# A change to a kernel

A Trainium2 kernel in Tile for eight cores. Each change is traced through the code before it is run; then its result is given, and at the end why.

## The reference

~~~python
import numpy as np
import jax
import jax.numpy as jnp
def _softmax(x, axis=-1):
    return jax.nn.softmax(x, axis=axis)
def _gelu(x):
    return jax.nn.gelu(x, approximate=True)
def _silu(x):
    return jax.nn.silu(x)
def _sigmoid(x):
    return jax.nn.sigmoid(x)
def _layernorm(x, axis=-1, eps=1e-05):
    m = jnp.mean(x, axis=axis, keepdims=True)
    v = jnp.var(x, axis=axis, keepdims=True)
    return (x - m) / jnp.sqrt(v + eps)
def _scatter_add(tgt, idx, src, axis=0):
    return tgt.at[idx].add(src)
def _segment_sum(src, seg, n):
    return jax.ops.segment_sum(src, seg, n)
kernel_name = 'mk_adaln_d1_jaxref_r8_ed8d82'
def setup_float32(seed: int=0):
    np.random.seed(seed)
    _w = jnp.asarray
    def _L0_attn_setup():
        import math
        import jax, jax.numpy as jnp
        import numpy as np
        B, T, E, H = (2, 256, 256, 16)
        D = E // H
        def _alibi_slopes(n):
            start = 2.0 ** (-2.0 ** (-(math.log2(n) - 3)))
            return np.array([start * start ** i for i in range(n)], dtype=np.float32)
        key = jax.random.key(0)
        ks = jax.random.split(key, 5)
        w_scale = 0.02
        return {'x': jax.random.normal(ks[0], (B, T, E), dtype=jnp.float32), 'Wq': jax.random.normal(ks[1], (E, E), dtype=jnp.float32) * w_scale, 'bq': jnp.zeros((E,), jnp.float32), 'Wk': jax.random.normal(ks[2], (E, E), dtype=jnp.float32) * w_scale, 'bk': jnp.zeros((E,), jnp.float32), 'Wv': jax.random.normal(ks[3], (E, E), dtype=jnp.float32) * w_scale, 'bv': jnp.zeros((E,), jnp.float32), 'Wo': jax.random.normal(ks[4], (E, E), dtype=jnp.float32) * w_scale, 'bo': jnp.zeros((E,), jnp.float32), 'slopes': jnp.asarray(_alibi_slopes(H))}
    _L0_attn_in = _L0_attn_setup()
    def _L0_ffn_setup():
        import jax, jax.numpy as jnp
        import numpy as np
        TOP_K = 4
        NUM_EXPERTS = 16
        key = jax.random.key(0)
        ks = jax.random.split(key, 6)
        B, S, H, I, E = (2, 128, 256, 224, NUM_EXPERTS)
        return {'x': jax.random.normal(ks[0], (B, S, H), dtype=jnp.float32), 'router_w': jax.random.normal(ks[1], (E, H), dtype=jnp.float32) * 0.02, 'expert_bias': jnp.zeros((E,), dtype=jnp.float32), 'gate_proj': jax.random.normal(ks[2], (E, H, I), dtype=jnp.float32) * 0.02, 'up_proj': jax.random.normal(ks[3], (E, H, I), dtype=jnp.float32) * 0.02, 'down_proj': jax.random.normal(ks[4], (E, I, H), dtype=jnp.float32) * 0.02}
    _L0_ffn_in = _L0_ffn_setup()
    _L0_c = _w((lambda *s: np.random.randn(*s).astype(np.float32) * 0.05)(1, 256))
    _L0_wmod = _w((lambda *s: np.random.randn(*s).astype(np.float32) * 0.05)(256, 6 * 256) * 256 ** (-0.5))
    _d = {'L0_attn_x': _L0_attn_in['x'], 'L0_attn_Wq': _L0_attn_in['Wq'], 'L0_attn_bq': _L0_attn_in['bq'], 'L0_attn_Wk': _L0_attn_in['Wk'], 'L0_attn_bk': _L0_attn_in['bk'], 'L0_attn_Wv': _L0_attn_in['Wv'], 'L0_attn_bv': _L0_attn_in['bv'], 'L0_attn_Wo': _L0_attn_in['Wo'], 'L0_attn_bo': _L0_attn_in['bo'], 'L0_attn_slopes': _L0_attn_in['slopes'], 'L0_ffn_router_w': _L0_ffn_in['router_w'], 'L0_ffn_expert_bias': _L0_ffn_in['expert_bias'], 'L0_ffn_gate_proj': _L0_ffn_in['gate_proj'], 'L0_ffn_up_proj': _L0_ffn_in['up_proj'], 'L0_ffn_down_proj': _L0_ffn_in['down_proj'], 'L0_c': _L0_c, 'L0_wmod': _L0_wmod}
    _x0 = _d['L0_attn_x']
    _d['L0_attn_x'] = jax.random.normal(jax.random.fold_in(jax.random.key(0), 1), (1, 1024, 256), dtype=_x0.dtype)
    del _x0
    return _d
def reference_float32(L0_attn_x, L0_attn_Wq, L0_attn_bq, L0_attn_Wk, L0_attn_bk, L0_attn_Wv, L0_attn_bv, L0_attn_Wo, L0_attn_bo, L0_attn_slopes, L0_ffn_router_w, L0_ffn_expert_bias, L0_ffn_gate_proj, L0_ffn_up_proj, L0_ffn_down_proj, L0_c, L0_wmod):
    def _L0_attn_ref(x, Wq, bq, Wk, bk, Wv, bv, Wo, bo, slopes):
        import math
        import jax, jax.numpy as jnp
        import numpy as np
        B, T, E, H = (2, 256, 256, 16)
        D = E // H
        def _alibi_slopes(n):
            start = 2.0 ** (-2.0 ** (-(math.log2(n) - 3)))
            return np.array([start * start ** i for i in range(n)], dtype=np.float32)
        b, t, e = x.shape
        h, d = (H, e // H)
        scaling = d ** (-0.5)
        q = (jnp.einsum('bte,fe->btf', x, Wq) + bq) * scaling
        k = jnp.einsum('bte,fe->btf', x, Wk) + bk
        v = jnp.einsum('bte,fe->btf', x, Wv) + bv
        q = q.reshape(b, t, h, d)
        k = k.reshape(b, t, h, d)
        v = v.reshape(b, t, h, d)
        scores = jnp.einsum('bihd,bjhd->bhij', q, k)
        pos = jnp.arange(t)
        alibi = -jnp.abs(pos[None, :] - pos[:, None]).astype(scores.dtype)
        scores = scores + slopes[:, None, None] * alibi
        probs = jax.nn.softmax(scores.astype(jnp.float32), axis=-1).astype(scores.dtype)
        out = jnp.einsum('bhij,bjhd->bihd', probs, v).reshape(b, t, e)
        return jnp.einsum('bte,fe->btf', out, Wo) + bo
    def _L0_ffn_ref(x, router_w, expert_bias, gate_proj, up_proj, down_proj):
        import jax, jax.numpy as jnp
        import numpy as np
        TOP_K = 4
        NUM_EXPERTS = 16
        logits = jnp.einsum('bsh,eh->bse', x, router_w) + expert_bias
        scores = jax.nn.softmax(logits, axis=-1)
        top_w, top_idx = jax.lax.top_k(scores, TOP_K)
        top_w = top_w / jnp.sum(top_w, axis=-1, keepdims=True)
        g = jnp.einsum('bsh,khe->bske', x, gate_proj)
        u = jnp.einsum('bsh,khe->bske', x, up_proj)
        act = jax.nn.silu(g) * u
        out = jnp.einsum('bske,keh->bskh', act, down_proj)
        sel = jnp.take_along_axis(out, top_idx[..., None], axis=2)
        return jnp.sum(sel * top_w[..., None], axis=2)
    x = L0_attn_x
    mod = (_silu(L0_c) @ L0_wmod).reshape(L0_c.shape[0], 6, 1, -1)
    sa, ca, ga, sb, cb, gb = (mod[:, 0], mod[:, 1], mod[:, 2], mod[:, 3], mod[:, 4], mod[:, 5])
    ga = (2 * (ga >= 0) - 1) * jnp.maximum(jnp.abs(ga), 0.25)
    gb = (2 * (gb >= 0) - 1) * jnp.maximum(jnp.abs(gb), 0.25)
    h = _layernorm(x, axis=-1) * (1 + ca) + sa
    x = x + ga * _L0_attn_ref(h, L0_attn_Wq, L0_attn_bq, L0_attn_Wk, L0_attn_bk, L0_attn_Wv, L0_attn_bv, L0_attn_Wo, L0_attn_bo, L0_attn_slopes)
    h = _layernorm(x, axis=-1) * (1 + cb) + sb
    x = x + gb * _L0_ffn_ref(h, L0_ffn_router_w, L0_ffn_expert_bias, L0_ffn_gate_proj, L0_ffn_up_proj, L0_ffn_down_proj)
    return x
_drawn_inputs = setup_float32
def setup_float32(seed=0):
    import zlib
    import numpy as np
    out = dict(_drawn_inputs(seed))
    spreads = {'L0_attn_bq': (0.0, 0.8),
     'L0_attn_bk': (0.0, 0.8),
     'L0_attn_bv': (0.0, 0.8),
     'L0_attn_bo': (0.0, 0.331),
     'L0_ffn_expert_bias': (0.0, 0.8)}
    factors = {'L0_attn_Wq': 8.0,
     'L0_attn_Wk': 8.0,
     'L0_attn_Wv': 8.0,
     'L0_attn_Wo': 6.051,
     'L0_attn_slopes': 8.0,
     'L0_ffn_router_w': 8.0,
     'L0_ffn_gate_proj': 8.0,
     'L0_ffn_up_proj': 8.0,
     'L0_ffn_down_proj': 8.0}
    for name, (base, spread) in spreads.items():
        noise = np.random.default_rng([zlib.crc32(name.encode()), seed]).standard_normal(out[name].shape)
        drawn = base * np.exp(spread * noise) if base else spread * noise
        out[name] = jnp.asarray(drawn.astype(out[name].dtype))
    for name, factor in factors.items():
        out[name] = (out[name] * factor).astype(out[name].dtype)
    return out
def setup_inputs():
    return {k: jnp.asarray(v).astype(jnp.bfloat16) for k, v in setup_float32(0).items()}
def reference(**inputs):
    out = reference_float32(**{k: v.astype(jnp.float32) for k, v in inputs.items()})
    return jax.tree.map(lambda v: v.astype(jnp.bfloat16), out)
~~~

## The kernel

This version passes the check below.

~~~python
import contextlib
import numpy as np
import concourse.bass as bass
from concourse import mybir
from concourse.replica_groups import get_cc_xor_peer_info
BF = mybir.dt.bfloat16
F32 = mybir.dt.float32
HF = mybir.dt.float16
ACT = mybir.ActivationFunctionType
ALU = mybir.AluOpType
SHIFT = 50.0
Z_LO, Z_HI = 1e-30, 1e33
def input_shard_spec():
    return {}
def _tables():
    p = np.arange(128)
    ident = np.eye(128, dtype=np.float32)
    negabs = -np.abs(p[:, None] - p[None, :]).astype(np.float32)
    d = p % 32
    mq = np.zeros((128, 128), np.float32)
    mq[d < 16] = 1.0
    mq[d == 16] = -4.0 * np.arange(128)
    mq[(d == 17) | (d == 18)] = 4.0
    mq[d == 19] = -4.0 * SHIFT
    gm = np.zeros((128, 128), np.float32)
    cs = np.zeros((128, 4), np.float32)
    for h in range(16):
        gm[h, (h % 4) * 32:(h % 4) * 32 + 32] = 1.0
        cs[h, h // 4] = 1.0
    cst = np.concatenate([ident, gm, cs, negabs, mq], axis=1).astype(np.float16)
    mk = np.zeros((8, 128, 8, 128), np.float32)
    lo = np.arange(128, dtype=np.float32)
    for pid in range(8):
        for k in range(8):
            jb = (pid + k) % 8
            s = float(np.sign(pid - jb))
            mk[pid, d < 16, k, :] = 1.0
            mk[pid, d == 16, k, :] = s
            mk[pid, d == 17, k, :] = s * (jb - pid) * 128.0
            mk[pid, d == 18, k, :] = s * lo
            mk[pid, d == 19, k, :] = 1.0
    return cst, mk.reshape(8 * 128, 1024).astype(np.float16)
def kernel(tc, ins, outs):
    nc = tc.nc
    out = outs[0]
    V, S, G, T = nc.vector, nc.scalar, nc.gpsimd, nc.tensor
    x = ins["L0_attn_x"]
    cst_np, mk_np = _tables()
    cst_d = nc.inline_tensor(cst_np, name="cst_tab")
    mk_d = nc.inline_tensor(mk_np, name="mk_tab")
    es = contextlib.ExitStack()
    sb = es.enter_context(tc.sbuf_pool(name="sb", bufs=1))
    pp = es.enter_context(tc.psum_pool(name="pp", bufs=1))
    Sb = [pp.tile([128, 2, 512], F32, name=f"S{i}") for i in range(2)]
    Ob = [pp.tile([128, 512], F32, name=f"O{i}") for i in range(2)]
    Pj = [pp.tile([128, 512], F32, name=f"J{i}")[:] for i in range(2)]
    rot = {"j": 0, "s": 0, "p": 0}
    def nxt(key, lst):
        rot[key] += 1
        return lst[rot[key] % len(lst)]
    def st(shape, dt, name):
        return sb.tile(shape, dt, name=name)
    xt = [st([128, 256], BF, f"xt{k}") for k in range(8)]
    ccol = st([128, 2], BF, "ccol")
    wm = st([128, 2, 1536], BF, "wm")
    cst = st([128, 516], HF, "cst")
    mk = st([128, 1024], HF, "mk")
    wqn = st([128, 2, 256], BF, "wqn")
    wkn = st([128, 2, 256], BF, "wkn")
    wvn = st([128, 2, 256], BF, "wvn")
    won = st([128, 2, 256], BF, "won")
    gk = st([16, 2, 32], BF, "gk")
    slbc = st([128, 16], BF, "slbc")
    ebbc = st([128, 16], BF, "ebbc")
    bvb = st([128, 2], BF, "bvb")
    bvc = st([128, 2], F32, "bvc")
    boc = st([128, 2], BF, "boc")
    rwn = st([16, 256], BF, "rwn")
    wgu = st([128, 16, 2, 2, 224], BF, "wgu")
    wdn = st([128, 28, 256], BF, "wdn")
    junk = st([128, 512], HF, "junk")
    es.enter_context(tc.manual_schedule(engines={mybir.EngineType.PE, mybir.EngineType.Activation,
                                                 mybir.EngineType.DVE, mybir.EngineType.SP,
                                                 mybir.EngineType.Pool}))
    S.preload_act_table_set("natural_log_exp_and_others")
    V.memset(gk[:], 0.0)
    V.memset(gk[:, 0, 17:20], 1.0)
    V.memset(gk[:, 1, 16:20], 1.0)
    V.memset(junk[:], 0.0)
    WkT = st([128, 2, 16, 32], BF, "WkT")
    WqT = st([128, 2, 16, 32], BF, "WqT")
    QBD = st([128, 4, 4, 128], HF, "QBD")
    Va = st([128, 8, 16, 17], HF, "Va")
    eps = st([128, 1], F32, "eps")
    V.memset(eps[:], 1e-5)
    V.memset(WkT[:], 0.0)
    V.memset(WqT[:], 0.0)
    V.memset(QBD[:], 0.0)
    V.memset(Va[:, :, :, 16:17], 1.0)
    wm_d = ins["L0_wmod"][:, :].rearrange("(p k) f -> p k f", k=2)
    def wn(ap):
        return ap.rearrange("(m p) e -> p m e", p=128)
    nc.sync.dma_start(out=ccol[:], in_=ins["L0_c"][0, :].rearrange("(p k) -> p k", k=2))
    wm_d = ins["L0_wmod"][:, :].rearrange("(p k) f -> p k f", k=2)
    def wn(ap):
        return ap.rearrange("(m p) e -> p m e", p=128)
    nc.scalar.dma_start(out=cst[:], in_=cst_d[:, :])
    nc.scalar.dma_start(out=wkn[:], in_=wn(ins["L0_attn_Wk"][:, :]))
    nc.scalar.dma_start(out=wqn[:], in_=wn(ins["L0_attn_Wq"][:, :]))
    nc.scalar.dma_start(out=wvn[:], in_=wn(ins["L0_attn_Wv"][:, :]))
    pid_s = nc.sync.partition_id()
    def ldx(k):
        off = ((pid_s + k) % 8) * 128
        nc.sync.dma_start(out=xt[k][:], in_=x[0, bass.ds(off, 128), :])
    ldx(0)
    ldx(1)
    nc.sync.dma_start(out=wm[:, :, 0:512], in_=wm_d[:, :, 0:512])
    nc.sync.dma_start(out=mk[:], in_=mk_d[bass.ds(pid_s * 128, 128), :])
    for k in range(2, 8):
        ldx(k)
    nc.sync.dma_start(out=wm[:, :, 512:1536], in_=wm_d[:, :, 512:1536])
    nc.sync.dma_start(out=won[:], in_=wn(ins["L0_attn_Wo"][:, :]))
    nc.sync.dma_start(out=rwn[:], in_=ins["L0_ffn_router_w"][:, :])
    with nc.allow_non_contiguous_dma("small bias vectors"):
        sl = ins["L0_attn_slopes"][:]
        G.dma_start(out=gk[:, 0, 16:17], in_=sl.rearrange("(h o) -> h o", o=1))
        G.dma_start(out=gk[:, 0, 0:16], in_=ins["L0_attn_bk"][:].rearrange("(h d) -> h d", d=16))
        G.dma_start(out=gk[:, 1, 0:16], in_=ins["L0_attn_bq"][:].rearrange("(h d) -> h d", d=16))
        G.dma_start(out=slbc[:], in_=sl.partition_broadcast(128))
    gp, up, dp = ins["L0_ffn_gate_proj"], ins["L0_ffn_up_proj"], ins["L0_ffn_down_proj"]
    dpf = dp[:, :, :].rearrange("e i h -> (e i) h").rearrange("(c p) h -> p c h", p=128)
    for g in range(4):
        es4 = slice(4 * g, 4 * g + 4)
        nc.sync.dma_start(out=wgu[:, es4, 0], in_=gp[es4].rearrange("e (p k) i -> p e k i", k=2))
        nc.sync.dma_start(out=wgu[:, es4, 1], in_=up[es4].rearrange("e (p k) i -> p e k i", k=2))
        nc.sync.dma_start(out=wdn[:, 7 * g:7 * g + 7], in_=dpf[:, 7 * g:7 * g + 7])
    ident = cst[:, 0:128]
    gmk = cst[0:16, 128:256]
    csl = cst[0:16, 256:260]
    negabs = cst[:, 260:388]
    mq = cst[:, 388:516]
    def warm(n, cols=512, bank=None):
        for _ in range(n):
            T.matmul((Sb[0][:, 0] if bank is None else bank)[:, 0:cols], lhsT=junk[:, 0:128], rhs=junk[:, 0:cols], start=True, stop=True)
    identb_t = st([128, 128], BF, "identb")
    mv = st([128, 8, 2], F32, "mv")
    rstd = st([128, 8], F32, "rstd")
    xh = [st([128, 2, 256], HF, f"xh{c}") for c in range(4)]
    hT = [st([128, 2, 256], HF, f"hT{c}") for c in range(4)]
    KT = [st([128, 4, 256], HF, f"KT{c}") for c in range(4)]
    Mq4 = st([128, 4, 128], HF, "Mq4")
    bst = [st([128, 6], F32, f"bst{i}") for i in range(4)]
    def ln_stats(k):
        V.bn_stats(out=bst[k % 4][:], in_=xt[k][:])
        V.bn_aggr(out=mv[:, k], in_=bst[k % 4][:])
    def ln_rstd(a, b):
        S.activation(out=rstd[:, a:b], in_=mv[:, a:b, 1], func=ACT.Ln, bias=eps[:])
        S.activation(out=rstd[:, a:b], in_=rstd[:, a:b], func=ACT.Exp, scale=-0.5)
    def ln_norm(k, eng=None):
        (eng or V).tensor_scalar(out=xh[k // 2][:, k % 2], in0=xt[k][:], scalar1=mv[:, k, 0:1],
                        scalar2=rstd[:, k:k + 1], op0=ALU.subtract, op1=ALU.mult)
    ce = st([128, 2], F32, "ce")
    sc = st([128, 2], F32, "sc")
    shl = st([128, 2, 2], BF, "shl")
    mod = st([128, 12], F32, "mod")
    mhl = st([128, 12, 2], F32, "mhl")
    wmv = wm[:].rearrange("p k (s u) -> p k s u", u=256)
    def modpart(lo, hi):
        mp = nxt("j", Pj)[:, 0:24].rearrange("p (a b) -> p a b", b=2)
        for ch in range(lo, hi):
            s, h = ch // 2, ch % 2
            for k in range(2):
                if s in (3, 4):
                    lw = wmv[:, k, s].rearrange("p (q two) -> p two q", two=2)[:, h]
                else:
                    lw = wmv[:, k, s, h * 128:(h + 1) * 128]
                T.matmul(mp[:, ch, :], lhsT=lw, rhs=shl[:, k, :], start=(ch == lo and k == 0),
                         stop=(ch == hi - 1 and k == 1), skip_group_check=True)
        V.tensor_copy(out=mhl[:, lo:hi], in_=mp[:, lo:hi])
        V.tensor_tensor(out=mod[:, lo:hi], in0=mhl[:, lo:hi, 0], in1=mhl[:, lo:hi, 1], op=ALU.add)
    def wtrans(src, dt=BF, bank=None):
        ps = (nxt("j", Pj) if bank is None else bank).bitcast(dt)[:, 0:512].rearrange("p (k m f) -> p k m f", k=2, m=2)
        for kk in range(2):
            for m in range(2):
                T.transpose(ps[:, kk, m, :], src[:, m, kk * 128:(kk + 1) * 128],
                            identb_t[:] if dt == BF else ident)
        return ps
    def padview(ps):
        return ps.rearrange("p k m (h d) -> p k (m h) d", d=16)
    gl = st([16, 2, 4, 32], HF, "gl")
    acol = st([128, 2, 4], F32, "acol")
    def fr_trans(c, split=False):
        ps = nxt("j", Pj).bitcast(HF)[:, 0:512].rearrange("p (k t) -> p k t", k=2)
        for kk in range(2):
            for b in range(2):
                T.transpose(ps[:, kk, b * 128:(b + 1) * 128], xh[c][:, b, kk * 128:(kk + 1) * 128], ident)
        for kk in range(2):
            if split and kk == 1:
                S.activation(out=hT[c][:, kk], in_=ps[:, kk], func=ACT.Identity, bias=mod[:, kk:kk + 1],
                             scale=mod[:, 2 + kk:3 + kk])
            else:
                V.tensor_scalar(out=hT[c][:, kk], in0=ps[:, kk], scalar1=mod[:, 2 + kk:3 + kk],
                                scalar2=mod[:, kk:kk + 1], op0=ALU.mult, op1=ALU.add)
    WkTf = WkT[:].rearrange("p k h d -> p k (h d)")
    WqTf = WqT[:].rearrange("p k h d -> p k (h d)")
    WvT = st([128, 2, 256], BF, "WvT")
    def fr_k_mm(c, half):
        ps = nxt("j", Pj).rearrange("p (a t) -> p a t", a=2)
        for c2 in range(2):
            cc = 2 * half + c2
            for kk in range(2):
                T.matmul(ps[:, c2], lhsT=WkTf[:, kk, cc * 128:(cc + 1) * 128], rhs=hT[c][:, kk],
                         start=(kk == 0), stop=(kk == 1))
        return ps
    def fr_k_ev(c, half, ps):
        for c2 in range(2):
            cc = 2 * half + c2
            V.scalar_tensor_tensor(out=KT[c][:, cc], in0=mk[:, c * 256:(c + 1) * 256],
                                   scalar=acol[:, 0, cc:cc + 1], in1=ps[:, c2], op0=ALU.mult, op1=ALU.add)
    def fr_k(c, half):
        fr_k_ev(c, half, fr_k_mm(c, half))
    qps = Ob[0][:].rearrange("p (a t) -> p a t", a=4)
    def fr_q_mm(half):
        for cc in range(2 * half, 2 * half + 2):
            T.matmul(qps[:, cc], lhsT=ident, rhs=Mq4[:, cc], start=True, stop=False)
            for kk in range(2):
                T.matmul(qps[:, cc], lhsT=WqTf[:, kk, cc * 128:(cc + 1) * 128], rhs=hT[0][:, kk, 0:128],
                         start=False, stop=(kk == 1))
    def fr_q_ev(half, r, eng):
        h2_ = slice(2 * half, 2 * half + 2)
        rs = slice(32 * r, 32 * r + 32)
        if eng is V:
            V.tensor_scalar(out=QBD[rs, h2_, r], in0=qps[rs, h2_], scalar1=0.25, scalar2=None, op0=ALU.mult)
        else:
            S.activation(out=QBD[rs, h2_, r], in_=qps[rs, h2_], func=ACT.Copy, scale=0.25)
    def fr_v(c):
        ps = nxt("j", Pj).rearrange("p (a t) -> p a t", a=2)
        for b in range(2):
            for kk in range(2):
                T.matmul(ps[:, b], lhsT=hT[c][:, kk, b * 128:(b + 1) * 128], rhs=WvT[:, kk],
                         start=(kk == 0), stop=(kk == 1))
        dst, src = Va[:, 2 * c:2 * c + 2, :, 0:16], ps.rearrange("p b (h d) -> p b h d", d=16)
        if c == 0:
            S.activation(out=dst, in_=src, func=ACT.Copy)
        else:
            V.tensor_copy(out=dst, in_=src)
    slI = st([128, 4, 4, 128], HF, "slI")
    slv = slbc[:].rearrange("p (c r) -> p c r", r=4)
    for c in range(4):
        G.tensor_tensor(out=slI[:, c], in0=ident.unsqueeze(1).broadcast_to([128, 4, 128]),
                        in1=slv[:, c].unsqueeze(2).broadcast_to([128, 4, 128]), op=ALU.mult)
    with nc.allow_non_contiguous_dma("small bias vectors"):
        G.dma_start(out=bvb[:], in_=ins["L0_attn_bv"][:].rearrange("(k p) -> p k", p=128))
        G.dma_start(out=boc[:], in_=ins["L0_attn_bo"][:].rearrange("(k p) -> p k", p=128))
        G.dma_start(out=ebbc[:], in_=ins["L0_ffn_expert_bias"][:].partition_broadcast(128))
    land = st([128, 8, 256], BF, "land")
    warm(5)
    V.tensor_copy(out=identb_t[:], in_=ident)
    S.activation(out=ce[:], in_=ccol[:], func=ACT.Exp, scale=-1.0)
    psk = wtrans(wkn)
    S.activation(out=WkT[:, :, :, 0:16], in_=padview(psk), func=ACT.Copy)
    V.tensor_scalar(out=ce[:], in0=ce[:], scalar1=1.0, scalar2=None, op0=ALU.add)
    V.reciprocal(out=ce[:], in_=ce[:])
    V.tensor_tensor(out=sc[:], in0=ce[:], in1=ccol[:], op=ALU.mult)
    V.tensor_copy(out=shl[:, :, 0], in_=sc[:])
    V.tensor_tensor(out=shl[:, :, 1], in0=sc[:], in1=shl[:, :, 0], op=ALU.subtract)
    V.tensor_copy(out=gk[:, 1, 17:19], in_=gk[:, 0, 16:17].broadcast_to([16, 2]))
    for q in range(2):
        V.tensor_tensor(out=gl[:, q], in0=gk[:, q].unsqueeze(1).broadcast_to([16, 4, 32]),
                        in1=gmk.rearrange("p (r d) -> p r d", d=32), op=ALU.mult)
    warm(1)
    psq = wtrans(wqn, bank=Sb[1][:, 0])
    S.activation(out=WqT[:, :, :, 0:16], in_=padview(psq), func=ACT.Copy)
    psv = wtrans(wvn, bank=Ob[1][:])
    S.activation(out=WvT[:].rearrange("p k f -> p (k f)"), in_=psv.rearrange("p k m f -> p (k m f)"),
                 func=ACT.Copy)
    aps = nxt("j", Pj)[:, 0:8].rearrange("p (q c) -> p q c", q=2)
    for q in range(2):
        T.matmul(aps[:, q], lhsT=gl[:, q].rearrange("p r d -> p (r d)"), rhs=csl, start=(q == 0),
                 stop=(q == 1), skip_group_check=True)
    ln_stats(0)
    V.tensor_copy(out=acol[:], in_=aps)
    ln_stats(1)
    ln_rstd(0, 2)
    for cc in range(4):
        V.tensor_scalar(out=Mq4[:, cc], in0=mq, scalar1=acol[:, 1, cc:cc + 1], scalar2=None, op0=ALU.mult)
    warm(2)
    modpart(0, 4)
    V.tensor_scalar(out=mod[:, 2:4], in0=mod[:, 2:4], scalar1=1.0, scalar2=None, op0=ALU.add)
    ln_norm(0)
    ln_norm(1)
    warm(3)
    fr_trans(0, True)
    warm(2)
    fr_q_mm(0)
    kp0 = fr_k_mm(0, 0)
    fr_q_mm(1)
    kp1 = fr_k_mm(0, 1)
    ln_stats(2)
    ln_stats(3)
    for r in range(4):
        fr_q_ev(0, r, S)
    ln_rstd(2, 4)
    fr_k_ev(0, 0, kp0)
    fr_q_ev(1, 0, V)
    fr_q_ev(1, 1, V)
    fr_k_ev(0, 1, kp1)
    warm(2)
    def qrest():
        fr_q_ev(1, 2, S)
        fr_q_ev(1, 3, S)
        ln_norm(2)
        ln_norm(3)
    def st47():
        for k in range(4, 8):
            ln_stats(k)
    def rs47():
        ln_rstd(4, 8)
        for k in range(4, 8):
            ln_norm(k, G)
        G.memset(land[:], 0.0)
    Pt = [st([128, 2, 4, 128], BF, f"P{i}") for i in range(4)]
    oh = [Ob[i][:, 0:136].rearrange("p (h d) -> p h d", d=17) for i in range(2)]
    def s_mm(b, hh):
        ps = nxt("s", Sb)
        c, off = b // 2, (b % 2) * 128
        for c2 in range(2):
            cc = 2 * hh + c2
            if b == 0:
                T.matmul(ps[:, c2], lhsT=negabs, rhs=slI[:, cc], start=True, stop=False)
            T.matmul(ps[:, c2], lhsT=KT[c][:, cc, off:off + 128], rhs=QBD[:, cc], start=(b != 0), stop=True)
        P = nxt("p", Pt)
        S.activation(out=P[:].rearrange("p a r q -> p a (r q)"), in_=ps[:], func=ACT.Exp)
        return P
    def pv_mm(b, hh, P, first, last):
        for c2 in range(2):
            for r in range(4):
                h = 4 * (2 * hh + c2) + r
                T.matmul(oh[hh][:, h % 8], lhsT=P[:, c2, r], rhs=Va[:, b, h],
                         start=first and c2 == 0 and r == 0, stop=last and c2 == 1 and r == 3,
                         skip_group_check=True)
    def attention(order, work):
        slots = [(b, hh) for b in order for hh in range(2)]
        pend = []
        n = 0
        for i, (b, hh) in enumerate(slots):
            P = s_mm(b, hh)
            pend.append((b, hh, P))
            for f in work[i] if i < len(work) else []:
                f()
            if len(pend) > 1:
                pv_mm(*pend.pop(0), first=n < 2, last=n >= 14)
                n += 1
        half_norm(0)
        pv_mm(*pend.pop(0), first=False, last=True)
        half_done(0)
        half_norm(1)
        half_done(1)
    sg = st([128, 2, 2], F32, "sg")
    ga = st([128, 2, 2], F32, "ga")
    wos = st([128, 2, 256], HF, "wos")
    WoT = st([128, 2, 256], HF, "WoT")
    gab = st([128, 2, 2], BF, "gab")
    xres = st([128, 256], F32, "xres")
    gbb = st([128, 256], F32, "gbb")
    rwT = st([128, 2, 16], BF, "rwT")
    ebh = st([128, 16], F32, "ebh")
    def prep1():
        modpart(4, 12)
        V.tensor_scalar(out=mod[:, 8:10], in0=mod[:, 8:10], scalar1=1.0, scalar2=None, op0=ALU.add)
        gv = mod[:].rearrange("p (a s k) -> p a s k", a=2, s=3)[:, :, 2]
        V.tensor_scalar(out=sg[:], in0=gv, scalar1=0.0, scalar2=2.0, op0=ALU.is_ge, op1=ALU.mult)
        V.tensor_scalar(out=sg[:], in0=sg[:], scalar1=-1.0, scalar2=None, op0=ALU.add)
        V.tensor_tensor(out=ga[:], in0=gv, in1=sg[:], op=ALU.mult)
        V.scalar_tensor_tensor(out=ga[:], in0=ga[:], scalar=0.25, in1=sg[:], op0=ALU.max, op1=ALU.mult)
        for m in range(2):
            V.tensor_scalar(out=wos[:, m], in0=won[:, m], scalar1=ga[:, 0, m:m + 1], scalar2=None,
                            op0=ALU.mult)
        V.tensor_tensor(out=gab[:, 0], in0=ga[:, 0], in1=boc[:], op=ALU.mult)
        V.tensor_copy(out=gab[:, 1], in_=ga[:, 1])
        V.tensor_copy(out=bvc[:], in_=bvb[:])
        V.tensor_scalar(out=ebh[:], in0=ebbc[:], scalar1=0.5, scalar2=None, op0=ALU.mult)
    def prep2():
        ps = wtrans(wos, HF)
        V.tensor_copy(out=WoT[:].rearrange("p k f -> p (k f)"), in_=ps.rearrange("p k m f -> p (k m f)"))
    def prep3():
        bps = nxt("j", Pj).rearrange("p (q m f) -> p q m f", q=2, m=2)
        for q in range(2):
            for m in range(2):
                T.matmul(bps[:, q, m], lhsT=gab[:, q, m:m + 1].broadcast_to([128, 128]), rhs=ident,
                         start=True, stop=True)
        V.tensor_tensor(out=xres[:], in0=bps[:, 0].rearrange("p m f -> p (m f)"), in1=xt[0][:], op=ALU.add)
        V.tensor_copy(out=gbb[:], in_=bps[:, 1].rearrange("p m f -> p (m f)"))
        rps = nxt("j", Pj).bitcast(BF)[:, 0:32].rearrange("p (k e) -> p k e", k=2)
        rwv = rwn[:].rearrange("e (p k) -> e k p", k=2)
        for k in range(2):
            T.transpose(rps[:, k], rwv[:, k], identb_t[0:16, 0:16])
        V.tensor_scalar(out=rwT[:], in0=rps, scalar1=0.5, scalar2=None, op0=ALU.mult)
    work = [[qrest, lambda: fr_v(0)], [lambda: fr_trans(1), st47], [lambda: fr_k(1, 0), rs47], [lambda: fr_k(1, 1)],
            [lambda: fr_v(1)],
            [lambda: fr_trans(2), prep1], [lambda: fr_k(2, 0)], [lambda: fr_k(2, 1)], [lambda: fr_v(2)],
            [lambda: fr_trans(3), prep2], [lambda: fr_k(3, 0)], [lambda: fr_k(3, 1)], [lambda: fr_v(3)], [prep3]]
    rz = st([128, 16], F32, "rz")
    an = st([128, 16, 16], HF, "an")
    aT = st([128, 2, 128], HF, "aT")
    x2 = st([128, 256], F32, "x2")
    bs2 = st([128, 6], F32, "bs2")
    mv2 = st([128, 2], F32, "mv2")
    rs2 = st([128, 1], F32, "rs2")
    x2h = st([128, 256], HF, "x2h")
    h2 = st([128, 2, 128], HF, "h2")
    lg = st([128, 16], F32, "lg")
    t8 = st([128, 8], F32, "t8")
    nb = st([128, 1], F32, "nb")
    zr = st([128, 16], F32, "zr")
    th = st([128, 16], F32, "th")
    dn = st([128, 16], F32, "dn")
    ex = st([128, 16], F32, "ex")
    wt = st([128, 16], F32, "wt")
    sm = st([128, 1], F32, "sm")
    xps_l = []
    def half_norm(i):
        hs = slice(8 * i, 8 * i + 8)
        V.reciprocal(out=rz[:, hs], in_=oh[i][:, :, 16])
        V.tensor_tensor(out=an[:, hs], in0=oh[i][:, :, 0:16],
                        in1=rz[:, hs].unsqueeze(2).broadcast_to([128, 8, 16]), op=ALU.mult)
    def half_done(i):
        hs = slice(8 * i, 8 * i + 8)
        tps = Pj[0].bitcast(HF)[:, 0:128]
        T.transpose(tps, an[:, hs].rearrange("p h d -> p (h d)"), ident)
        V.tensor_scalar(out=aT[:, i], in0=tps, scalar1=bvc[:, i:i + 1], scalar2=None, op0=ALU.add)
        warm(1)
        T.matmul(Pj[1][:, 0:256], lhsT=aT[:, i], rhs=WoT[:, i], start=(i == 0), stop=(i == 1))
    def chain():
        V.tensor_tensor(out=x2[:], in0=Pj[1][:, 0:256], in1=xres[:], op=ALU.add)
        V.bn_stats(out=bs2[:], in_=x2[:])
        V.bn_aggr(out=mv2[:], in_=bs2[:])
        S.activation(out=rs2[:], in_=mv2[:, 1:2], func=ACT.Ln, bias=eps[:])
        S.activation(out=rs2[:], in_=rs2[:], func=ACT.Exp, scale=-0.5)
        S.preload_act_table(ACT.Silu)
        V.tensor_scalar(out=x2h[:], in0=x2[:], scalar1=mv2[:, 0:1], scalar2=rs2[:], op0=ALU.subtract,
                        op1=ALU.mult)
        warm(6)
        hps = [Pj[k].bitcast(HF)[:, 0:128] for k in range(2)]
        x2v = x2h[:].rearrange("p (q k) -> p k q", k=2)
        for k in range(2):
            T.transpose(hps[k], x2v[:, k], ident)
        V.tensor_scalar(out=h2[:, 0], in0=hps[0], scalar1=mod[:, 8:9], scalar2=mod[:, 6:7], op0=ALU.mult,
                        op1=ALU.add)
        S.activation(out=h2[:, 1], in_=hps[1], func=ACT.Identity, bias=mod[:, 7:8], scale=mod[:, 9:10])
    def router():
        warm(1)
        lps = Ob[1][:, 0:16]
        for k in range(2):
            T.matmul(lps, lhsT=h2[:, k], rhs=rwT[:, k], start=(k == 0), stop=(k == 1))
        V.tensor_tensor(out=lg[:], in0=lps, in1=ebh[:], op=ALU.add)
        V.max(out=t8[:], in_=lg[:])
        S.activation(out=th[:], in_=lg[:], func=ACT.Tanh, bias=t8[:, 0:1], scale=-1.0)
        V.memset(t8[:, 4:8], 3.0e38)
        V.match_replace(out=zr[:], in_to_replace=t8[:], in_values=lg[:], imm_value=-3.0e38)
        V.tensor_scalar(out=dn[:], in0=th[:], scalar1=1.0, scalar2=None, op0=ALU.add)
        V.reciprocal(out=dn[:], in_=dn[:])
        V.scalar_tensor_tensor(out=ex[:], in0=th[:], scalar=-1.0, in1=dn[:], op0=ALU.add, op1=ALU.mult)
        V.scalar_tensor_tensor(out=wt[:], in0=zr[:], scalar=-3.0e38, in1=ex[:], op0=ALU.is_equal,
                               op1=ALU.mult, accum_out=sm[:])
    act = st([128, 16 * 224], BF, "act")
    actT = st([128, 28, 128], BF, "actT")
    silb = [st([128, 2, 224], BF, f"sil{i}") for i in range(3)]
    fps = Ob[0][:, 0:256]
    def gu_mm(pr, ps):
        for e2 in range(2):
            for k in range(2):
                T.matmul(ps[e2][:, 0:448], lhsT=h2[:, k], rhs=wgu[:, 2 * pr + e2, :, k, :],
                         start=(k == 0), stop=(k == 1))
    def gu_act(pr, ps):
        sl_ = silb[pr % 3]
        if len(ps) == 3:
            S.activation(out=sl_[:], in_=ps[2][:, :, 0:224], func=ACT.Silu)
        else:
            for e2 in range(2):
                S.activation(out=sl_[:, e2], in_=ps[e2][:, 0:224], func=ACT.Silu)
        for e2 in range(2):
            e = 2 * pr + e2
            V.scalar_tensor_tensor(out=act[:, e * 224:(e + 1) * 224], in0=ps[e2][:, 224:448],
                                   scalar=wt[:, e:e + 1], in1=sl_[:, e2], op0=ALU.mult, op1=ALU.mult)
    tb = [Ob[1][:], Pj[0], Pj[1]]
    def tr(i):
        g, half = divmod(i, 2)
        c0, n = (7 * g, 3) if half == 0 else (7 * g + 3, 4)
        ps = tb[i % 3].bitcast(BF)[:, 0:512].rearrange("p (a t) -> p a t", a=4)
        for j in range(n):
            T.transpose(ps[:, j], act[:, (c0 + j) * 128:(c0 + j + 1) * 128], identb_t[:])
        if half == 1:
            S.activation(out=actT[:, c0:c0 + n], in_=ps[:, 0:n], func=ACT.Copy)
        else:
            V.tensor_copy(out=actT[:, c0:c0 + n], in_=ps[:, 0:n])
    def down(i):
        g, half = divmod(i, 2)
        c0, n = (7 * g, 3) if half == 0 else (7 * g + 3, 4)
        for ch in range(c0, c0 + n):
            T.matmul(fps, lhsT=actT[:, ch], rhs=wdn[:, ch], start=(ch == 0), stop=(ch == 27))
    flag_v = []
    def ffn(first):
        sv = [[b[:, 0], b[:, 1], b[:]] for b in Sb]
        bufs = [sv[0], sv[1], Pj, sv[0], sv[1], sv[0], sv[1], sv[0]]
        gu_mm(0, bufs[0])
        gu_mm(1, bufs[1])
        gu_mm(2, bufs[2])
        gu_act(0, bufs[0])
        gu_act(1, bufs[1])
        gu_act(2, bufs[2])
        if first:
            guard_mm()
            guard_flag()
        for p in range(3, 8):
            gu_mm(p, bufs[p])
            tr(p - 3)
            gu_act(p, bufs[p])
            if p >= 4:
                down(p - 4)
            if first and p == 6:
                flag_v.append(nc.values_load(flag[0:1, 0:1], min_val=0, max_val=1))
        for i in range(5, 8):
            tr(i)
            down(i - 1)
        down(7)
    okg = st([128, 2, 16], BF, "okg")
    ones = st([128, 1], BF, "ones")
    cnt = st([1, 1], F32, "cnt")
    flag = st([1, 1], mybir.dt.int32, "flag")
    G.memset(ones[:], 1.0)
    def guard_rows():
        G.tensor_scalar(out=okg[:, 0], in0=rz[:], scalar1=1.0 / Z_HI, scalar2=None, op0=ALU.is_ge)
        G.tensor_scalar(out=okg[:, 1], in0=rz[:], scalar1=1.0 / Z_LO, scalar2=None, op0=ALU.is_le)
    def guard_mm():
        T.matmul(Ob[0][0:1, 256:288], lhsT=ones[:], rhs=okg[:].rearrange("p a h -> p (a h)"), start=True, stop=True)
    def guard_flag():
        V.tensor_reduce(out=cnt[:], in_=Ob[0][0:1, 256:288], op=ALU.add, axis=mybir.AxisListType.X)
        V.tensor_scalar(out=flag[:], in0=cnt[:], scalar1=4096.0, scalar2=None, op0=ALU.is_equal)
    rowmax = st([128, 16], F32, "rowmax")
    selA = st([128, 4, 128], HF, "selA")
    def true_max_shift():
        for h in range(16):
            cc, r = divmod(h, 4)
            ps = nxt("s", Sb)
            pv = ps[:].rearrange("p a f -> p (a f)")
            for c in range(4):
                T.matmul(pv[:, c * 256:(c + 1) * 256], lhsT=QBD[:, cc, r], rhs=KT[c][:, cc], start=(c % 2 == 0),
                         stop=(c % 2 == 1 and c != 1), skip_group_check=True)
                if c == 1:
                    T.matmul(pv[:, 0:128], lhsT=slI[:, cc, r], rhs=negabs, start=False, stop=True,
                             skip_group_check=True)
            V.tensor_reduce(out=rowmax[:, h:h + 1], in_=pv, op=ALU.max, axis=mybir.AxisListType.X)
        V.memset(selA[:], 0.0)
        V.tensor_scalar(out=selA[:].rearrange("p c (r d) -> p c r d", d=32)[:, :, :, 19],
                        in0=rowmax[:].rearrange("p (c r) -> p c r", r=4), scalar1=-1.0, scalar2=None, op0=ALU.mult)
        for cc in range(4):
            T.matmul(Pj[0][:, cc * 128:(cc + 1) * 128], lhsT=selA[:, cc], rhs=ident, start=True, stop=True)
        dps = Pj[0].rearrange("p (c q) -> p c q", c=4)
        for r in range(4):
            rs = slice(32 * r, 32 * r + 32)
            V.tensor_tensor(out=QBD[rs, :, r], in0=QBD[rs, :, r], in1=dps[rs], op=ALU.add)
    order = [1, 0, 2, 3, 4, 5, 6, 7]
    attention(order, work)
    guard_rows()
    chain()
    router()
    ffn(True)
    with tc.If(flag_v[0] == 0, preferred_fallthrough_block=False):
        true_max_shift()
        attention(order, [])
        chain()
        router()
        ffn(False)
    y = st([128, 256], F32, "y")
    yb = st([128, 256], BF, "yb")
    V.reciprocal(out=sm[:], in_=sm[:])
    V.scalar_tensor_tensor(out=y[:], in0=fps, scalar=sm[:], in1=gbb[:], op0=ALU.mult, op1=ALU.mult)
    V.tensor_tensor(out=yb[:], in0=y[:], in1=x2[:], op=ALU.add)
    with tc.collective(replica_groups=[list(range(8))], shared_outs=[land[:]], sems=1) as cc:
        for arm in tc.SwitchCoreId([mybir.EngineType.Pool], n=128):
            rank = arm.logical % 8
            base = arm.logical - rank
            if rank == 0:
                tot = 0
                for r in range(1, 8):
                    info = get_cc_xor_peer_info(base + r, r, node_id_4=arm.node_id_4)
                    tot += bin(info.peer_dma_mask).count("1")
                cc.wait_entry_barrier(synchronizes=[land[:]])
                cc.wait_inc(cc.sems[0], tot, acquire=[land[:]])
            else:
                info = get_cc_xor_peer_info(base + rank, rank, node_id_4=arm.node_id_4)
                cc.remote_dma(land[:, rank, :], yb[:], remote_sem=cc.sems[0], pid=info.peer_pid,
                              routing_id=info.peer_routing_id, dma_engine_mask=info.peer_dma_mask)
    nc.sync.dma_start(out=out[0, 0:128, :], in_=yb[:])
    nc.scalar.dma_start(out=out[0, 128:1024, :].rearrange("(r p) f -> p r f", p=128), in_=land[:, 1:8, :])
    es.close()
~~~

## The check

Each version is built for the chip and then run in the instruction-level simulator with its race detector on. The run must end, and the outputs must be finite and agree with the reference within bounds. A version can fail by a data race, a semaphore race, a deadlock, NaN or inf, wrong values, a read of memory that it has not written, or a refusal by the build. The simulator fills memory that was never written with NaN and refuses most reads of bytes that still belong to an earlier tile. Tile gives a tile its slot at its first write; tiles of one tag take their slots in the order in which the code first writes them, while other ready work may be reordered; a deadlock over slots is found when the kernel is built. The race detector takes semaphore waits and drains, with what follows from them, as order. Queue order serves between TensorE's matmuls and transposes, except in the row-tile case below; on another engine it does not order a compute instruction's write after an earlier compute instruction's read, whatever the distance. It also counts as data races, when nothing orders them, two engines on one PSUM bank and 32-partition quadrant, reads included; two matmuls from different row tiles of one tiling mode into one bank and quadrant; and two Pool instructions in which different Q7 cores both read or both write the same 16 partitions, the cores being counted from each operand's start partition. A wait on an engine's compute instruction covers its earlier compute instructions. Most reads of SBUF or PSUM bytes last written under another tensor's name are refused, padding included.

## Change 1, to the kernel above

~~~diff
--- before.py
+++ after.py
@@ -8,8 +8,8 @@
 HF = mybir.dt.float16
 ACT = mybir.ActivationFunctionType
 ALU = mybir.AluOpType
-SHIFT = 50.0
-Z_LO, Z_HI = 1e-30, 1e33
+SHIFT = 100.0
+Z_LO, Z_HI = 1e-20, 1e33
 def input_shard_spec():
     return {}
 def _tables():
~~~

### Trace

1. Hunk by hunk.
- `SHIFT = 50.0` becomes `100.0`. It is used once, in `mq[d == 19] = -4.0 * SHIFT`, hence in `cst`, `Mq4`, `qps` and row 19 of each 32-row group of `QBD`.
- `Z_LO` goes from `1e-30` to `1e-20`. It is used once, in `guard_rows`, as the immediate `1.0 / Z_LO`. No shape, bank, semaphore, tag or index changes.

2. Is the larger table value representable? `mq` at d == 19 is -400, exact in fp16. `acol[:, 1]` at d = 19 is 1, because `V.memset(gk[:, 1, 16:20], 1.0)` is overwritten only in columns 17 and 18. `Mq4` is -400, and `qps` holds -400 plus a zero projection, since `WqT` is padded with zeros there. `fr_q_ev` scales by 0.25, so `QBD` row 19 is -100. On the key side, `mk` at d = 19 is 1 and `gk[:, 0, 19]` is 1. Every score therefore gets exactly -100, with no rounding loss.

3. What does the exponential produce? `P` is bf16, written by `S.activation(... func=ACT.Exp)` on s - 100. Score size: Wq and Wk have std 0.16 over 256 inputs, so q and k have std about 2.6, or about 2.7 with bias. A 16-term dot product scaled by 0.25 has std about 7. ALiBi slopes run from 5.66 (head 0) down to 0.03 (head 15).
   - Typical key, s = 0: exp(-100) = 3.7e-44, below even the smallest bf16 subnormal (about 9e-41, or e^-92). It becomes 0.
   - A key needs s of about 8 or more to leave anything in bf16, and about 13 to be a normal number.
   - Under the old shift, exp(-50) = 2e-22, well inside the range.

4. Can a whole row vanish? For head 0 the effective candidates are the query's own key and neighbours reduced by 5.66, 11.3, 17 and so on. The row maximum is below 8 for a large share of the 128 queries on a core. For those rows all 1024 elements of `P` are 0, so column 16 of `oh[0]`, the sum against `V.memset(Va[:, :, :, 16:17], 1.0)`, is exactly 0. The numerators in columns 0 to 15 are 0 too.

5. What follows in `half_norm(0)`? `V.reciprocal(out=rz[:, hs], in_=oh[i][:, :, 16])` takes 1/0, which is inf. The next line multiplies `oh[i][:, :, 0:16]` = 0 by `rz` = inf, which is NaN in `an`. No clamp stands between them. `T.transpose` and the matmul with `WoT` spread the NaN over the query's row of `Pj[1]`, and `x2`, `h2`, `lg`, `wt` and `fps` follow.

6. Does the guard close this? `guard_rows` runs after `attention(order, work)`. inf >= 1e-33 holds and inf <= 1e20 fails, so the count is below 4096, `flag` is 0, and the `tc.If` body runs. Rows with a tiny nonzero sum also fail, since 1e-20 asks for a log-sum above about 54. The guard does detect the condition, but only after inf and NaN exist in `rz` and `an`.

7. Would the second pass give right values? `true_max_shift` reads `QBD` and `KT`, both finite. Scores around -90 are reduced to `rowmax`. `selA` holds its negation in fp16, with step 1/16 at most, shared by all keys of a row and so harmless. Row 19 becomes about -max(s), so Z is near 1 or more. `an`, `aT`, `x2`, `sm`, `wt`, `act` and `fps` are all rewritten, and their matmul groups begin with `start=True`. `xres`, `gbb` and `WoT` do not depend on the first pass. The final output would be finite and close to the reference.

8. Are there legality or order problems? The immediate 1e20 fits fp32. No instruction is added or removed, so waits and spaces are unchanged. The fallback body was already built. The semaphores that Tile places around it are not printed.

9. Weighing. The certain event is inf in `rz` and NaN in `an` on the main path, on every schedule and long before the branch. The repaired output is the only argument for a pass, and it depends on non-finite intermediates being tolerated. The forecast is that the non-finite values met on the way are the first failure, with a pass through the fallback as the main alternative.

Verdict before the run: it produces NaN or inf (chance of passing: 30 in 100).

### Result

The version produced NaN or inf.

~~~text
concourse.bass_interp.WorkerFailure: Worker process crashed during simulation: 1 (exit code 1), 2 (exit code 1), 3 (exit code 1), 4 (exit code 1), 5 (exit code 1), 6 (exit code 1), 7 (exit code 1), 8 (exit code 1)
Worker 1 raised bass_rust.NonfiniteError: rz_343 has 11488 nonfinite elements, 70.1171875%
(The other workers' errors are in this exception's `raised`, and on stderr.)
~~~

## Trying a fix

Steps 4 and 5 found this fault: Worker 1's `rz_343`, with 11488 nonfinite elements (70.1171875%), is `rz`, and `SHIFT = 100.0` set it off. A repair that keeps both constants can bound the sum before the reciprocal, at a floor under `Z_LO` that `guard_rows` still rejects; `half_norm` serves both passes.

~~~diff
--- before.py
+++ after.py
@@ -422,5 +422,6 @@
     def half_norm(i):
         hs = slice(8 * i, 8 * i + 8)
-        V.reciprocal(out=rz[:, hs], in_=oh[i][:, :, 16])
+        V.tensor_scalar(out=rz[:, hs], in0=oh[i][:, :, 16], scalar1=1e-30, scalar2=None, op0=ALU.max)
+        V.reciprocal(out=rz[:, hs], in_=rz[:, hs])
         V.tensor_tensor(out=an[:, hs], in0=oh[i][:, :, 0:16],
                         in1=rz[:, hs].unsqueeze(2).broadcast_to([128, 8, 16]), op=ALU.mult)
~~~

A vanished sum becomes 1e-30, `rz` about 1e30 and `an` zero, so the first pass stays finite. Since 1e30 exceeds 1e20, `flag` is 0 and `true_max_shift` repairs the scores. The floor leaves the second pass alone, where each sum is near 1 or more. No space or bank is added. The main risk is the fallback body, which this run must execute: a race or a rounding fault there would now show. Chance of passing: 77 in 100.

The patched version passed the check.

The run confirms that a floor under the sum keeps the first pass finite. By the code, a floored row gives `rz` near 1e30, which `guard_rows` rejects, so the pass also covers `true_max_shift` and the second attention, chain, router and FFN; the patched version was not run on a chip. The patch cures the fault and keeps both constants. It adds one Vector instruction per half. A core on which a sum vanishes takes its output from the second pass with or without the floor, because the guard rejects the row either way; the floor removes only the nonfinite values of the first pass.

## Why change 1 failed

The rule that decides is arithmetic plus the check's demand for finite values: a zero sum has no finite reciprocal, and the check refuses the value when the first pass reads it, whatever a later branch would do with it. Before the change, a shift of 50 left even a key with s = 0 inside the bf16 range.

On a chip only the checker objects: `flag` would come out 0, and `true_max_shift` with the second pass rewrites every value that held inf or NaN (not run there).

The trace in hindsight. Steps 3 to 5 decided it, and they hold.

The "large share" of empty rows in step 4 was an estimate; the message does not give the share per head. Step 9's doubt, whether nonfinite intermediates before the fallback are tolerated, is settled: the check does not tolerate them. Step 7's second pass was not reached in the failing run. With the sum floored, the patched version passed with this shift, and by the code that pass goes through the second pass, which bears step 7 out.

To carry over. When a constant softmax shift is raised, compute the smallest row maximum minus the shift against the underflow limit of the dtype that stores the exponentials. A guard that runs after the reciprocal may repair the output, but it does not keep the first pass finite; a floor under the sum does, and it must lie where the guard still rejects the row.
